# A change to a kernel

A Trainium2 kernel in Tile. Each change is traced through the code before it is run; then its result is given, and at the end why.

## The inputs

From the reference program:

~~~python
kernel_name = 'mk_flamingo_gated_d1_seqx_r2_ee6b0b'
~~~

The reference program's inputs, by name, type and shape:

~~~text
x: float32 [32, 100, 512]
ctx_1024: float32 [32, 722, 512]
mask_BxS2_bk1: bool [32, 722]
g_xattn: float32 [1]
g_ffn: float32 [1]
L0_xattn_W: float32 [512, 512]
L0_xattn_final_v: float32 [1, 512]
L0_ffn_clip_x: float32 [1]
L0_ffn_clip_down: float32 [1]
L0_ffn_w_gate: float32 [1408, 512]
L0_ffn_w_up: float32 [1408, 512]
L0_ffn_w_down: float32 [512, 1408]
~~~

## The kernel

This version passes the check below.

~~~python
import math
from contextlib import ExitStack
from functools import partial
from heapq import heapify, heappop, heappush
from itertools import cycle
from types import GeneratorType
import concourse.bass as bass
import concourse.tile as tile
from concourse import mybir
from concourse.masks import make_identity
from concourse._compat import with_exitstack
F32 = mybir.dt.float32
F32R = mybir.dt.float32r
BF16 = mybir.dt.bfloat16
I32 = mybir.dt.int32
U8 = mybir.dt.uint8
AF = mybir.ActivationFunctionType
ALU = mybir.AluOpType
AX = mybir.AxisListType
PSUM = bass.MemoryType.PSUM
P = 128
B, S, D = 32, 100, 512
S2 = 722
NL = 4
FF = 1408
NFC = D // P
NIC = FF // P
GB = 4
NG = B // GB
NP = B // 2
TB = GB * S
NT = B * S
NTT = NT // P
LN_EPS = 1e-5
QMAX = 127.0
MAGIC = 12582912.0
MASKED = -1e30
NO_SYNC = mybir.DependencyInfo(mybir.DependencyClass.NoSync, mybir.DependencyReason.DATA)
def _plan():
    order = [r for g in range(NG) for r in (g, B // 2 - 1 - g, B // 2 + g, B - 1 - g)]
    caps = []
    for r in order:
        u = (B - r) / (B + 1)
        c = S2 // 4 * (u + 0.75 * math.sqrt(u * (1.0 - u) / (B + 2))) + 1.0
        caps.append(min(S2 // 4, 2 * math.ceil(c / 2)))
    return order, caps
ORDER, CAPS = _plan()
NKG = [sum(CAPS[g * GB : (g + 1) * GB]) for g in range(NG)]
KMAX = max(CAPS)
NX = 16
def run_events(events):
    heap = list(events)
    heapify(heap)
    n = len(heap)
    while heap:
        time, _, fn = heappop(heap)
        gen = fn()
        if not isinstance(gen, GeneratorType):
            continue
        delay = next(gen, None)
        if delay is not None:
            heappush(heap, (time + delay, n, partial(resumed, gen)))
            n += 1
def resumed(gen):
    return gen
def finished(gen):
    while True:
        try:
            next(gen)
        except StopIteration as end:
            return end.value
def first_key(i):
    return sum(CAPS[i // GB * GB : i])
class Common:
    def __init__(self, nc, **kw):
        self.nc = nc
        self.__dict__.update(kw)
    def ln_stats(self, pool, src, mv, b):
        nc = self.nc
        st = pool.tile([S, nc.vector.BN_STATS_DIM], F32, tag="bnst", name=f"bnst{b}")
        nc.vector.bn_stats(st, src)
        nc.vector.bn_aggr(mv[:, b, :], st)
    def ln_rstd(self, mv, rstd, b0, n):
        nc, sl = self.nc, slice(b0, b0 + n)
        nc.gpsimd.tensor_scalar(rstd[:, sl], mv[:, sl, 1], LN_EPS, 1.0, ALU.add, ALU.mult)
        nc.gpsimd.tensor_tensor(rstd[:, sl], rstd[:, sl], self.nhalf[:, :n], ALU.pow)
    def ln_apply(self, dst, src, mv, rstd, b):
        self.nc.vector.tensor_scalar(dst, src, mv[:, b, 0:1], rstd[:, b : b + 1], ALU.subtract, ALU.mult)
    def weight_tile(self, pool, ps, src, row0, width, scale_col, dst, slots=None):
        nc = self.nc
        pieces = [(c, min(D, width - c)) for c in range(0, width, D)]
        name = f"{dst.name}_{row0}"
        ws, wqs, inv = {}, {}, {}
        def load(k):
            c, n = pieces[k]
            ws[k] = next(slots)[:, :n] if slots else pool.tile([P, n], F32, tag="wnat", bufs=4, name=f"wn_{name}_{c}")
            nc.sync.dma_start(out=ws[k], in_=src[row0 : row0 + P, c : c + n])
        def scale():
            big = pool.tile([P, len(pieces)], F32, tag="wbig", name=f"wb_{name}")
            for k in range(len(pieces)):
                nc.vector.tensor_reduce(big[:, k : k + 1], ws[k], AX.X, ALU.max, apply_absolute_value=True)
            if len(pieces) > 1:
                nc.vector.tensor_reduce(big[:, 0:1], big, AX.X, ALU.max)
            nc.vector.tensor_scalar_mul(scale_col, big[:, 0:1], 1.0 / QMAX)
            inv[0] = pool.tile([P, 1], F32, tag="winv", name=f"wi_{name}")
            nc.vector.reciprocal(inv[0], scale_col)
        def quantise(k):
            c, n = pieces[k]
            w = ws.pop(k)
            wqs[k] = pool.tile([P, n], BF16, tag="wq", bufs=4, name=f"wq_{name}_{c}")
            nc.gpsimd.tensor_scalar(w, w, inv[0], MAGIC, ALU.mult, ALU.add)
            nc.gpsimd.tensor_scalar(wqs[k], w, -MAGIC, 1.0, ALU.add, ALU.mult)
        def transpose(k):
            c0, m = pieces[k][0] // P, pieces[k][1] // P
            wq = wqs.pop(k)
            tp = ps.tile([P, m, P], BF16, tag="misc", name=f"wtp_{name}_{c0}")
            for c in range(m):
                nc.tensor.transpose(tp[:, c, :], wq[:, c * P : (c + 1) * P], self.identb)
            yield 0.3
            nc.scalar.copy(dst[:, c0 : c0 + m, row0 : row0 + P], tp)
        return load, scale, [(partial(quantise, k), partial(transpose, k)) for k in range(len(pieces))]
    def start(self, pool):
        self.xs = [t.rearrange("p (j c s) -> p j c s", j=GB, c=NFC) for t in
                   (self.raw_ctx[:, : GB * NFC * S], self.wT.rearrange("p c d -> p (c d)")[:, : GB * NFC * S])]
        tiles = [pool.tile([S, D], F32, name=f"x{n}") for n in range(NX)]
        self.xr = {i: tiles[i % NX] for i in range(B)}
        self.mv1 = pool.tile([S, B, 2], F32, name="mv1")
        self.rstd1 = pool.tile([S, B], F32, name="rstd1")
        self.mv2 = pool.tile([S, B, 2], F32, name="mv2")
        self.rstd2 = pool.tile([S, B], F32, name="rstd2")
    def load_batch(self, i):
        return self.nc.values_load_multi_w_load_instructions(
            self.perm[0:1, i : i + 1], engines=[mybir.EngineType.SP], min_val=0, max_val=B - 1,
            skip_runtime_bounds_check_because="a batch's index, by its rank")
    def batch(self, i):
        if i not in self.regs:
            self.regs[i] = self.load_batch(i)[1][0]
        return self.regs[i]
    def load_x(self, i):
        self.nc.sync.dma_start(out=self.xr[i], in_=self.x[bass.ds(self.batch(i), 1)].rearrange("o p d -> p (o d)"))
    def load_ctx(self, i):
        k0, n = first_key(i) * NFC, CAPS[i] * NFC
        self.nc.sync.dma_start(
            out=self.raw_ctx[:, k0 : k0 + n],
            in_=self.ctx_t[bass.ds(self.batch(i), 1), :, S2 * NFC - n :].rearrange("o p n -> p (o n)"))
    def load_xs(self, g):
        self.nc.sync.dma_start(
            out=self.xs[g % 2], in_=self.xn2_dram[g * GB : (g + 1) * GB].rearrange("j p (c s) -> p j c s", c=NFC))
    def out_scale(self, pool, ps):
        nc = self.nc
        sdp = ps.tile([P, D], F32, tag="misc", name="sdp")
        for c in range(NFC):
            dg = pool.tile([P, P], F32, tag="dg", name=f"dg{c}")
            nc.gpsimd.tensor_scalar(dg, self.ident, self.sd[:, c : c + 1], 1.0, ALU.mult, ALU.mult)
            nc.tensor.matmul(sdp[:, c * P : (c + 1) * P], self.ones, dg, start=True, stop=True)
            yield 0.5
        nc.vector.tensor_scalar_mul(self.oscale, sdp, self.tanh_f)
    def x2_prep(self, pool, ps, xn, i):
        nc = self.nc
        tp = ps.tile([P, NFC, S], F32, tag="misc", name=f"x2tp{i}")
        for c in range(NFC):
            nc.tensor.transpose(tp[:, c, :], xn[:, c * P : (c + 1) * P], self.ident[:S, :S])
        t = pool.tile([P, NFC * S], F32, tag="xs2", name=f"xs2_{i}")
        tp = tp.rearrange("p c s -> p (c s)")
        yield 0.4
        nc.scalar.copy(t, tp)
        nc.vector.tensor_reduce(self.amax[:, i : i + 1], tp, AX.X, ALU.max, apply_absolute_value=True)
        return lambda: nc.sync.dma_start(out=self.xn2_dram[i], in_=t)
    def weight_work(self):
        c = self
        work = [(c.w_gate, i * P, D, c.sg[:, i : i + 1], c.wgT) for i in range(NIC)]
        work += [(c.w_up, i * P, D, c.su[:, i : i + 1], c.wuT) for i in range(NIC)]
        work += [(c.w_down, i * P, FF, c.sd[:, i : i + 1], c.wdT) for i in range(NFC)]
        return work
def general_attention(tc, cm, apool):
    nc = tc.nc
    KC = (S2 + P - 1) // P
    KLAST = S2 - (KC - 1) * P
    NFULL = (KC - 1) * P
    HALVES = ((0, 362), (362, 360))
    with ExitStack() as es:
        p2 = es.enter_context(tc.tile_pool(name="gp2", bufs=2))
        ps_k = es.enter_context(tc.tile_pool(name="gps_k", bufs=2, space=PSUM))
        ps_1 = es.enter_context(tc.tile_pool(name="gps_1", bufs=1, space=PSUM))
        wT = cm.wT
        ctxT, vnat, msk, qT, kT, prob, pv, sums = ({} for _ in range(8))
        xr = cm.xr
        def load_x(g):
            for i in range(g * GB, (g + 1) * GB):
                cm.load_x(i)
        def load_ctx(b):
            v = cm.batch(b)
            c = p2.tile([P, S2 * NFC], F32, tag="ctxT", name=f"gctxT{b}")
            nc.sync.dma_start(out=c, in_=cm.ctx_t[bass.ds(v, 1)].rearrange("o p n -> p (o n)"))
            m = p2.tile([S, S2], U8, tag="mask", name=f"gmask{b}")
            nc.sync.dma_start(out=m, in_=cm.mask[bass.ds(v, 1), :].to_broadcast([S, S2]))
            t = p2.tile([P, KC, D], F32, tag="vnat", name=f"gvnat{b}")
            nc.sync.dma_start(out=t[:, : KC - 1, :],
                              in_=cm.ctx_nat[bass.ds(v, 1), :NFULL, :].rearrange("o (c p) d -> p (o c) d", p=P))
            nc.sync.dma_start(out=t[:KLAST, KC - 1, :],
                              in_=cm.ctx_nat[bass.ds(v, 1), NFULL:, :].rearrange("o p d -> p (o d)"))
            ctxT[b], msk[b], vnat[b] = c.rearrange("p (k c e) -> p k c e", c=NFC, e=2), m, t
        def ln1(g):
            for j in range(GB):
                cm.ln_stats(p2, xr[g * GB + j], cm.mv1, g * GB + j)
            cm.ln_rstd(cm.mv1, cm.rstd1, g * GB, GB)
        def ln2(g):
            cm.ln_rstd(cm.mv2, cm.rstd2, g * GB, GB)
            for j in range(GB):
                b = g * GB + j
                cm.ln_apply(xr[b], xr[b], cm.mv2, cm.rstd2, b)
                finished(cm.x2_prep(p2, ps_1, xr[b], b))()
        def q_pair(pr):
            xnT = p2.tile([P, NFC, 2 * S], F32, tag="xnT", name=f"gxnT{pr}", bufs=1)
            for j in range(2):
                b = 2 * pr + j
                xn = p2.tile([S, D], F32, tag="xn", name=f"gxn{b}")
                cm.ln_apply(xn, xr[b], cm.mv1, cm.rstd1, b)
                tp = ps_1.tile([P, NFC, S], F32, tag="misc", name=f"gxtp{b}")
                for c in range(NFC):
                    nc.tensor.transpose(tp[:, c, :], xn[:, c * P : (c + 1) * P], cm.ident[:S, :S])
                nc.scalar.copy(xnT[:, :, j * S : (j + 1) * S], tp)
            q = p2.tile([P, NL, 2 * S], F32, tag="qT", name=f"gqT{pr}")
            for lp in range(NL // 2):
                qp = ps_1.tile([P, 2, 2 * S], F32, tag="misc", name=f"gqp{pr}_{lp}")
                for k in range(2):
                    l = 2 * lp + k
                    for c in range(NFC):
                        nc.tensor.matmul(qp[:, k, :], wT[:, c, l * P : (l + 1) * P], xnT[:, c, :],
                                         start=(c == 0), stop=(c == NFC - 1))
                for k in range(2):
                    l = 2 * lp + k
                    nc.vector.tensor_scalar(q[:, l, :], qp[:, k, :], 0.0, cm.fv[:, l : l + 1], ALU.max, ALU.mult)
            qT[pr] = q
        def k_proj(b, l):
            k = p2.tile([P, S2], F32, tag="kT", name=f"gkT{b}_{l}", bufs=3)
            for k0, n in HALVES:
                kp = ps_k.tile([P, n], F32, tag="kp", name=f"gkp{b}_{l}_{k0}")
                for c in range(NFC):
                    nc.tensor.matmul(kp, wT[:, c, l * P : (l + 1) * P],
                                     ctxT[b][:, k0 // 2 : (k0 + n) // 2, c, :],
                                     start=(c == 0), stop=(c == NFC - 1))
                if k0 == 0:
                    nc.scalar.activation(k[:, :n], kp, AF.Relu)
                else:
                    nc.vector.tensor_scalar_max(k[:, k0:], kp, 0.0)
            kT[b, l] = k
        def scores(b, l):
            k, pr = kT.pop((b, l)), b // 2
            sp = ps_1.tile([S, 2, 512], F32, tag="sc", name=f"gsc{b}_{l}")
            e = p2.tile([S, S2], F32, tag="prob", name=f"gprob{b}_{l}", bufs=3)
            for a, (k0, n) in enumerate(HALVES):
                nc.tensor.matmul(sp[:, a, :n], qT[pr][:, l, (b % 2) * S : (b % 2 + 1) * S], k[:, k0 : k0 + n],
                                 start=True, stop=True)
            for a, (k0, n) in enumerate(HALVES):
                nc.vector.scalar_tensor_tensor(e[:, k0 : k0 + n], msk[b][:, k0 : k0 + n], MASKED, sp[:, a, :n],
                                               ALU.mult, ALU.add)
            nmax = p2.tile([S, 1], F32, tag="nmax", name=f"gnmax{b}_{l}")
            nc.vector.tensor_reduce(nmax, e, AX.X, ALU.max, negate=True)
            if l == 0:
                sums[b] = p2.tile([S, NL], F32, tag="sums", name=f"gsums{b}")
            nc.scalar.activation(e, e, AF.Exp, bias=nmax, accum_out=sums[b][:, l : l + 1])
            prob[b, l] = e
        def prob_t(b, l):
            e = prob.pop((b, l))
            tp = ps_1.tile([P, 2, 512], F32, tag="pT", name=f"gpT{b}_{l}")
            eT = p2.tile([P, KC, S], F32, tag="eT", name=f"geT{b}_{l}")
            for c in range(KC - 1):
                nc.tensor.transpose(tp[:, 0, c * S : (c + 1) * S], e[:, c * P : (c + 1) * P], cm.ident[:S, :S])
            nc.tensor.transpose(tp[:KLAST, 1, :S], e[:, (KC - 1) * P :], cm.ident[:S, :S])
            nc.vector.tensor_copy(eT[:, : KC - 1, :].rearrange("p c s -> p (c s)"), tp[:, 0, : (KC - 1) * S])
            nc.scalar.copy(eT[:KLAST, KC - 1, :], tp[:KLAST, 1, :S])
            return eT
        def attend(b, l, eT):
            if l == 0:
                pv[b] = ps_1.tile([S, D], F32, tag="pv", name=f"gpv{b}")
            cols = slice(l * P, (l + 1) * P)
            for c in range(KC):
                kc = P if c < KC - 1 else KLAST
                nc.tensor.matmul(pv[b][:, cols], eT[:kc, c, :], vnat[b][:kc, c, cols],
                                 start=(c == 0), stop=(c == KC - 1))
            if l == NL - 1:
                r = p2.tile([S, NL], F32, tag="r", name=f"gr{b}")
                nc.vector.reciprocal(r, sums.pop(b))
                nc.vector.tensor_scalar_mul(r, r, cm.tanh_x[:S])
                for ll in range(NL):
                    cols = slice(ll * P, (ll + 1) * P)
                    nc.vector.scalar_tensor_tensor(xr[b][:, cols], pv[b][:, cols], r[:, ll : ll + 1], xr[b][:, cols],
                                                   ALU.mult, ALU.add)
                nc.sync.dma_start(out=cm.x2_dram[b], in_=xr[b])
                cm.ln_stats(p2, xr[b], cm.mv2, b)
        weights = cm.weight_work()
        load_ctx(0)
        load_x(0)
        load_x(1)
        load_ctx(1)
        ln1(0)
        ln1(1)
        steps = [(b, l) for b in range(B) for l in range(NL)]
        n = len(steps)
        for i in range(n + 2):
            if i < n:
                b, l = steps[i]
                k_proj(b, l)
                if i == 0:
                    q_pair(0)
            eT = prob_t(*steps[i - 2]) if i >= 2 else None
            if 1 <= i <= n:
                scores(*steps[i - 1])
            if i >= 2:
                pb, pl = steps[i - 2]
                attend(pb, pl, eT)
                if pl == NL - 1:
                    if pb + 2 < B:
                        load_ctx(pb + 2)
                    if pb % GB == GB - 1:
                        g = pb // GB
                        ln2(g)
                        if g + 2 < NG:
                            load_x(g + 2)
                            ln1(g + 2)
            if i < n:
                if b % 2 == 1 and l == 1 and b // 2 + 1 < B // 2:
                    q_pair(b // 2 + 1)
                elif weights and b >= 2:
                    load, scale, parts = cm.weight_tile(p2, ps_1, *weights.pop(0))
                    for k in range(len(parts)):
                        load(k)
                    scale()
                    for quantise, transpose in parts:
                        quantise()
                        finished(transpose())
        assert not weights
        finished(cm.out_scale(p2, ps_1))
        cm.load_xs(0)
        cm.load_xs(1)
def short_attention(tc, cm, apool):
    nc = tc.nc
    with ExitStack() as es:
        p2 = es.enter_context(tc.tile_pool(name="w2", bufs=2))
        ps = es.enter_context(tc.tile_pool(name="wps", bufs=2, space=PSUM))
        nmask = p2.tile([B, KMAX], BF16, name="nmask", bufs=1)
        cH, cL, xn1, xT, qT, kT, val, prob, xn2, store, bias = ({} for _ in range(11))
        xr = cm.xr
        raw_ctx = cm.raw_ctx
        nb = apool.tile([S, B], F32, name="nb")
        wH = apool.tile([P, NFC, D], F32R, name="wH")
        wL = apool.tile([P, NFC, D], F32R, name="wL")
        def split_w(l):
            cols = slice(l * P, (l + 1) * P)
            nc.scalar.copy(wH[:, :, cols], cm.wT[:, :, cols])
            yield 0.6
            nc.vector.tensor_tensor(wL[:, :, cols], cm.wT[:, :, cols], wH[:, :, cols].bitcast(F32), ALU.subtract)
        def load_v(i):
            v, val[i] = cm.batch(i), []
            for c in range(chunks(i)):
                t = p2.tile([P, D], F32, tag="v", name=f"v{i}_{c}", bufs=11)
                k0 = S2 - (chunks(i) - c) * P
                nc.sync.dma_start(out=t, in_=cm.ctx_nat[bass.ds(v, 1), k0 : k0 + P, :].rearrange("o p d -> p (o d)"))
                val[i].append(t)
        def chunks(i):
            return (CAPS[i] + P - 1) // P
        def split_ctx(g, each=False):
            cH[g] = p2.tile([P, NFC, NKG[g]], F32R, tag="cH", name=f"cH{g}", bufs=1)
            cL[g] = p2.tile([P, NFC, NKG[g]], F32R, tag="cL", name=f"cL{g}", bufs=1)
            pieces = [(first_key(i), CAPS[i]) for i in range(g * GB, (g + 1) * GB)] if each else [(0, NKG[g])]
            for k0, n in pieces:
                r = raw_ctx[:, k0 * NFC : (k0 + n) * NFC].rearrange("p (k c e) -> p c k e", c=NFC, e=2)
                H, L = (t[g][:, :, k0 : k0 + n].rearrange("p c (k e) -> p c k e", e=2) for t in (cH, cL))
                nc.scalar.copy(H, r)
                yield 0.7 if each else 1.5
                nc.vector.tensor_tensor(L, r, H.bitcast(F32), ALU.subtract)
        def normalise(dst, src, i, rstd):
            nc.scalar.activation(dst, src, AF.Identity, bias=nb[:, i : i + 1], scale=rstd[:, i : i + 1])
        def stats(i, mv, rstd):
            cm.ln_stats(p2, xr[i], mv, i)
            yield 0.7
            cm.ln_rstd(mv, rstd, i, 1)
            nc.gpsimd.tensor_scalar(nb[:, i : i + 1], mv[:, i, 0:1], rstd[:, i : i + 1], -1.0, ALU.mult, ALU.mult)
        def warm_up(n):
            t = ps.tile([P, P], F32, tag="misc", name="warm")
            for _ in range(n):
                nc.tensor.matmul(t, cm.ones, cm.ident, start=True, stop=True)
        def ln1(i):
            return stats(i, cm.mv1, cm.rstd1)
        def x_apply(i):
            xn1[i] = p2.tile([S, D], F32, tag="xn2" if i in (2, 3) else "xn", name=f"xn{i}")
            normalise(xn1[i], xr[i], i, cm.rstd1)
        def x_prep(i):
            g, j = i // GB, i % GB
            if j == 0:
                xT[g] = tuple(p2.tile([P, NFC, TB], F32R, tag=f"xT{n}", name=f"xT{n}{g}", bufs=1) for n in "HL")
            xn = xn1.pop(i)
            tp = ps.tile([P, NFC, S], F32, tag="sc" if i in (2, 3) else "misc", name=f"xtp{i}")
            for c in range(NFC):
                nc.tensor.transpose(tp[:, c, :], xn[:, c * P : (c + 1) * P], cm.ident[:S, :S])
            H, L = (t[:, :, j * S : (j + 1) * S] for t in xT[g])
            yield 0.42
            nc.scalar.copy(H, tp)
            yield 0.42
            nc.vector.tensor_tensor(L, tp, H.bitcast(F32), ALU.subtract)
        def project(dst, l, H, L):
            cols = slice(l * P, (l + 1) * P)
            terms = [(w, t, c) for w, t in ((wH, H), (wL, H), (wH, L)) for c in range(NFC)]
            for n, (w, t, c) in enumerate(terms):
                nc.tensor.matmul(dst, w[:, c, cols], t[:, c, :], start=(n == 0), stop=(n == len(terms) - 1))
        def q_proj(g, l):
            if l == 0:
                qT[g] = p2.tile([P, NL, TB], F32, tag="qT", name=f"qT{g}")
            qp = ps.tile([P, TB], F32, tag="kp", name=f"qp{g}_{l}")
            project(qp, l, *xT[g])
            yield 2.1
            nc.vector.tensor_scalar(qT[g][:, l, :], qp, 0.0, cm.fv[:, l : l + 1], ALU.max, ALU.mult)
        def k_proj(g, l):
            if l == 0:
                kT[g] = p2.tile([P, NL, NKG[g]], F32, tag="kT", name=f"kT{g}")
            kp = ps.tile([P, NKG[g]], F32, tag="kp", name=f"kp{g}_{l}")
            project(kp, l, cH[g], cL[g])
            yield 2.1
            nc.scalar.activation(kT[g][:, l, :], kp, AF.Relu)
        units = [(i, h0, NL // chunks(i)) for i in range(B) for h0 in range(0, NL, NL // chunks(i))]
        of_group = [[n for n, u in enumerate(units) if u[0] // GB == g] for g in range(NG)]
        def scores(n):
            i, h0, nh = units[n]
            g, j, c = i // GB, i % GB, CAPS[i]
            w, k0 = chunks(i) * P, first_key(i)
            sp = ps.tile([S, nh, w], F32, tag="sc", name=f"sc{n}")
            nc.tensor.matmul(sp[:, :, :c], cm.pick[:, i : i + 1].to_broadcast([B, S]),
                             nmask[:, KMAX - c :].rearrange("b (o k) -> b o k", o=1).to_broadcast([B, nh, c]),
                             start=True, stop=False)
            for h in range(nh):
                nc.tensor.matmul(sp[:, h, :c], qT[g][:, h0 + h, j * S : (j + 1) * S], kT[g][:, h0 + h, k0 : k0 + c],
                                 start=False, stop=(h == nh - 1))
            e = p2.tile([S, nh, w], F32, tag="e", name=f"e{n}", bufs=3)
            if c < w:
                nc.gpsimd.memset(e[:, :, : w - c], 0.0)
            yield 0.88
            nmax = p2.tile([S, nh], F32, tag="nmax", name=f"nmax{n}")
            nc.vector.tensor_reduce(nmax, sp[:, :, :c], AX.X, ALU.max, negate=True)
            yield 0.42
            sums = p2.tile([S, nh], F32, tag="sums", name=f"sums{n}", bufs=3)
            for h in range(nh):
                nc.scalar.activation(e[:, h, w - c :], sp[:, h, :c], AF.Exp, bias=nmax[:, h : h + 1],
                                     accum_out=sums[:, h : h + 1])
            prob[n] = e, sums
        def prob_t(n):
            e, sums = prob[n]
            e = e.rearrange("s h k -> s (h k)")
            tp = ps.tile([P, 4, S], F32, tag="pT", name=f"pT{n}", bufs=1)
            for c in range(4):
                nc.tensor.transpose(tp[:, c, :], e[:, c * P : (c + 1) * P], cm.ident[:S, :S])
            eT = p2.tile([P, 4, S], F32, tag="eT", name=f"eT{n}")
            yield 0.35
            nc.scalar.copy(eT, tp)
            r = p2.tile([S, units[n][2], 1], F32, tag="r", name=f"r{n}")
            nc.vector.reciprocal(r[:, :, 0], sums)
            nc.vector.tensor_scalar_mul(r, r, cm.tanh_x[:S])
            prob[n] = eT, r
        def attend(n):
            i, h0, nh = units[n]
            eT, r = prob.pop(n)
            m = chunks(i)
            pv = ps.tile([S, nh, P], F32, tag="pv", name=f"pv{n}", bufs=1)
            for h in range(nh):
                cols = slice((h0 + h) * P, (h0 + h + 1) * P)
                for c in range(m):
                    nc.tensor.matmul(pv[:, h, :], eT[:, h * m + c, :], val[i][c][:, cols],
                                     start=(c == 0), stop=(c == m - 1))
            yield 0.88
            t = p2.tile([S, nh, P], F32, tag="av", name=f"av{n}")
            nc.vector.tensor_tensor(t, pv, r.to_broadcast([S, nh, P]), ALU.mult)
            yield 0.63
            xs = xr[i][:, h0 * P : (h0 + nh) * P]
            nc.gpsimd.tensor_tensor(xs, xs, t.rearrange("s h d -> s (h d)"), ALU.add)
        def ln2(i):
            return stats(i, cm.mv2, cm.rstd2)
        def x2_apply(i):
            xn2[i] = p2.tile([S, D], F32, tag="xn2", name=f"xn2_{i}")
            normalise(xn2[i], xr[i], i, cm.rstd2)
        def x2_prep(i):
            store[i] = yield from cm.x2_prep(p2, ps, xn2.pop(i), i)
        def store_x2(i):
            nc.sync.dma_start(out=cm.x2_dram[i], in_=xr[i])
        def store_xn2(i):
            store.pop(i)()
        ev = []
        def at(time, fn, *a):
            ev.append((time, len(ev), partial(fn, *a)))
        U = 3.5
        starts = [0.0] + [20.0 + 8 * U * g for g in range(NG)]
        nc.vector.tensor_scalar_mul(nmask, cm.mrow[:, S2 - KMAX :], MASKED)
        for g in range(NG):
            t0, t1 = starts[g], starts[g + 1]
            first = GB * g
            if g == 0:
                at(-9.0, warm_up, 10)
                for l in range(NL):
                    at((-8.0, -0.5, 1.0, 1.6)[l], split_w, l)
                at(-7.0, split_ctx, 0, True)
                for j in range(GB):
                    at(-9.0, cm.load_x, j)
                    at(-0.4 + 0.4 * j, ln1, j)
                    at(2.4 + 0.8 * j, x_apply, j)
                    at((3.9, 5.7, 5.8, 5.9)[j], x_prep, j)
                for l in range(NL):
                    at(2.0 * l, k_proj, 0, l)
                    at(7.9 + 2.0 * l, q_proj, 0, l)
            else:
                before = starts[g - 1]
                at(t0 + 0.2, split_ctx, g)
                for l in range(NL):
                    at(t0 + U * l, q_proj, g, l)
                    at(t0 + U * (l + 4), k_proj, g, l)
                for j in range(GB):
                    if g == 1:
                        at(6.0 + 2.0 * j, ln1, first + j)
                        at(13.0 + 1.2 * j, x_apply, first + j)
                        at(14.8 + 1.2 * j, x_prep, first + j)
                    else:
                        at(before + U * (1.0 + 1.0 * j), ln1, first + j)
                        at(before + U * (3.0 + 1.0 * j), x_apply, first + j)
                        at(before + U * (4.1 + 1.0 * j), x_prep, first + j)
            for j in range(GB):
                i = first + j
                if g > 0:
                    at(starts[g - 1] + (-6.0 if g == 1 else U * (-3.5 + j)), cm.load_x, i)
                    at(starts[g - 1] + (0.5 + j if g == 1 else U * (2.0 + 0.3 * j)), cm.load_ctx, i)
                at(t0 + (12.0 + j if g == 0 else U * (3.5 + 1.3 * j)), load_v, i)
            nu = len(of_group[g])
            step = 8 * U / nu if g + 1 < NG else 3.0
            for k, n in enumerate(of_group[g]):
                i = units[n][0]
                t = t1 + 0.3 + step * k
                at(t, scores, n)
                at(t + 4.5, prob_t, n)
                at(t + 8.0, attend, n)
                if k + 1 == nu or units[of_group[g][k + 1]][0] != i:
                    late = 0.0 if g + 1 == NG else 1.0
                    at(t + 10.5 + late, ln2, i)
                    at(t + 13.0 + 2 * late, x2_apply, i)
                    at(t + 15.0 + 4 * late, x2_prep, i)
                    at(t + 12.0 + 2 * late, store_x2, i)
                    at(t + 17.0 + 5 * late, store_xn2, i)
        work = cm.weight_work()
        slots = cycle([cm.wT[:, c, :] for c in range(NFC)])
        t, dt = 4.0, (starts[NG] - 12.0) / sum((w[2] + D - 1) // D for w in work)
        for w in work:
            load, scale, steps = cm.weight_tile(p2, ps, *w, slots=slots)
            for k in range(len(steps)):
                at(t + k * dt, load, k)
            last = t + (len(steps) - 1) * dt
            at(last + 4.0, scale)
            for k, (quantise, transpose) in enumerate(steps):
                at(last + 5.5 + k * dt, quantise)
                at(last + 10.0 + k * dt, transpose)
            t += len(steps) * dt
        at(t + 14.0, cm.out_scale, p2, ps)
        at(starts[NG] + 14.0, cm.load_xs, 0)
        at(starts[NG] + 15.0, cm.load_xs, 1)
        with tc.manual_schedule():
            run_events(ev)
def ffn(tc, cm, es_w):
    with ExitStack() as ctx:
        _ffn(ctx, tc, cm, es_w)
def _ffn(ctx, tc, cm, es_w):
    nc = tc.nc
    ident, ones, nmagic, pmagic, amax = cm.ident, cm.ones, cm.nmagic, cm.pmagic, cm.amax
    sg, su, wgT, wuT, wdT = cm.sg, cm.su, cm.wgT, cm.wuT, cm.wdT
    hpool = ctx.enter_context(tc.tile_pool(name="h", bufs=1))
    h = hpool.tile([P, NIC, NT], F32, name="h")
    hmax = cm.hmax
    def global_scale(ps, parts, sig, k):
        mx, gm, sc, inv = (cm.small[:, 4 * k + j : 4 * k + j + 1] for j in range(4))
        nc.vector.tensor_reduce(mx, parts, AX.X, ALU.max)
        nc.vector.tensor_scalar_mul(cm.diag, ident, mx)
        every = ps.tile([P, P], F32, name=f"every{k}", tag="gs", bufs=1)
        nc.tensor.matmul(every, ones, cm.diag, start=True, stop=True)
        nc.vector.tensor_reduce(gm, every, AX.X, ALU.max)
        nc.vector.tensor_scalar(sc, gm, sig, 1.0 / QMAX, ALU.mult, ALU.mult)
        nc.vector.reciprocal(inv, sc)
        return sc, inv
    def quantise(q, t, inv, on_act, last):
        if on_act:
            nc.scalar.activation(t, t, AF.Identity, bias=pmagic, scale=inv)
        else:
            nc.vector.tensor_scalar(t, t, inv, MAGIC, ALU.mult, ALU.add)
        nc.vector.tensor_scalar(t, t, MAGIC + QMAX, MAGIC - QMAX - 1.0, ALU.min, ALU.max)
        if last is nc.scalar:
            nc.scalar.activation(q, t, AF.Identity, bias=nmagic)
        else:
            last.tensor_scalar(q, t, -MAGIC, 1.0, ALU.add, ALU.mult)
    with tc.tile_pool(name="ffn", bufs=2) as fp, tc.tile_pool(name="ps_f", bufs=3, space=PSUM) as ps_f:
        xq = {}
        def quantise_x(g, parts):
            xq[g] = fp.tile([P, GB, NFC, S], BF16, name=f"xq{g}", tag="xq")
            n = NFC // parts
            for c in range(0, NFC, n):
                quantise(xq[g][:, :, c : c + n, :], cm.xs[g % 2][:, :, c : c + n, :], sx_inv,
                         parts == 1 or c > 0, nc.vector if parts > 1 else nc.gpsimd)
        sx, sx_inv = global_scale(ps_f, amax, cm.sig_x, 0)
        sgx = fp.tile([P, NIC], F32, name="sgx", bufs=1)
        sux = fp.tile([P, NIC], F32, name="sux", bufs=1)
        quantise_x(0, NFC)
        nc.vector.tensor_scalar_mul(sgx, sg, sx)
        nc.vector.tensor_scalar_mul(sux, su, sx)
        for g in range(NG):
            for i in range(NIC):
                gp = ps_f.tile([P, TB], F32, name=f"gp{g}_{i}", tag="gp")
                up = ps_f.tile([P, TB], F32, name=f"up{g}_{i}", tag="up")
                for dst, w in ((gp, wgT), (up, wuT)):
                    for c in range(NFC):
                        nc.tensor.matmul(dst, w[:, c, i * P : (i + 1) * P], xq[g][:, :, c, :],
                                         start=(c == 0), stop=(c == NFC - 1))
                hs = h[:, i, g * TB : (g + 1) * TB]
                sl = fp.tile([P, TB], F32, name=f"sl{g}_{i}", tag="sl")
                nc.scalar.activation(sl, gp, AF.Silu, scale=sgx[:, i : i + 1])
                nc.vector.scalar_tensor_tensor(hs, up, sux[:, i : i + 1], sl, ALU.mult, ALU.mult)
                nc.vector.tensor_reduce(hmax[:, g * NIC + i : g * NIC + i + 1], hs, AX.X, ALU.max,
                                        apply_absolute_value=True)
                if i == 2 and g + 1 < NG:
                    quantise_x(g + 1, 1)
                if i == 4 and g + 2 < NG:
                    cm.load_xs(g + 2)
    es_w.close()
    with tc.tile_pool(name="o", bufs=4) as op, tc.tile_pool(name="ps_o", bufs=4, space=PSUM) as ps_o:
        sh, sh_inv = global_scale(ps_o, hmax, cm.sig_d, 1)
        oscale = cm.oscale
        x2 = {}
        def load2(t):
            x2[t] = op.tile([P, D], F32, name=f"x2_{t}", tag="x2")
            nc.sync.dma_start(out=x2[t], in_=cm.x2_dram.rearrange("b s d -> (b s) d")[t * P : (t + 1) * P, :])
        for t in range(3):
            load2(t)
        stored, reg = [], {}
        for t in range(NTT):
            hs = h[:, :, t * P : (t + 1) * P]
            hq = op.tile([P, NIC, P], BF16, name=f"hq{t}", tag="hq", bufs=3)
            if t == 0:
                for i in range(0, NIC, 3):
                    n = min(3, NIC - i)
                    quantise(hq[:, i : i + n, :], hs[:, i : i + n, :], sh_inv, i > 0, nc.vector)
                nc.gpsimd.tensor_scalar(oscale, oscale, sh, 1.0, ALU.mult, ALU.mult)
            else:
                quantise(hq, hs, sh_inv, t % 2 == 1, nc.scalar)
            if t + 3 < NTT:
                load2(t + 3)
            o = ps_o.tile([P, D], F32, name=f"o{t}", tag="o", bufs=3)
            for i in range(NIC):
                nc.tensor.matmul(o, hq[:, i, :], wdT[:, i, :], start=(i == 0), stop=(i == NIC - 1))
            os = op.tile([P, D], F32, name=f"os{t}", tag="os")
            nc.vector.tensor_tensor(os, o, oscale, ALU.mult)
            nc.gpsimd.tensor_tensor(os, os, x2.pop(t), ALU.add)
            for i in range(t * P // S, ((t + 1) * P - 1) // S + 1):
                if i not in reg:
                    loads, (reg[i],) = cm.load_batch(i)
                    if len(stored) > 4:
                        tc.add_manual_dep(loads[0].ins, stored[-4].name, NO_SYNC, reason="registers are few")
                r0, r1 = max(i * S, t * P), min((i + 1) * S, (t + 1) * P)
                d = nc.sync.dma_start(
                    out=cm.out[bass.ds(reg[i], 1), r0 - i * S : r1 - i * S, :].rearrange("o s d -> s (o d)"),
                    in_=os[r0 - t * P : r1 - t * P, :])
                tc.declare_no_dep(d.ins, group="out", reason="the places of different batches differ")
                tc.add_to_no_dep_group("out", d.ins)
                stored.append(d.ins)
@with_exitstack
def gated_xattn_ffn(ctx: ExitStack, tc: tile.TileContext, x, ctx_nat, ctx_t, mask, plan, g_xattn, g_ffn,
                    w_t, final_v, clip_x, clip_down, w_gate, w_up, w_down, out):
    nc = tc.nc
    const = ctx.enter_context(tc.tile_pool(name="const", bufs=1))
    dram = ctx.enter_context(tc.tile_pool(name="dram", bufs=1, space=bass.MemoryType.DRAM))
    x2_dram = dram.tile([B, S, D], F32, name="x2d", tag="x2d")
    xn2_dram = dram.tile([B, P, NFC * S], F32, name="xn2d", tag="xn2d")
    ident = const.tile([P, P], F32, name="ident")
    identb = const.tile([P, P], BF16, name="identb")
    ones = const.tile([P, P], F32, name="ones")
    nmagic = const.tile([P, 1], F32, name="nmagic")
    pmagic = const.tile([P, 1], F32, name="pmagic")
    nhalf = const.tile([S, GB], F32, name="nhalf")
    amax = const.tile([P, B], F32, name="amax")
    raw = const.tile([P, 4], F32, name="raw")
    act = const.tile([P, 4], F32, name="act")
    tanh_x, tanh_f, sig_x, sig_d = (act[:, j : j + 1] for j in range(4))
    fv = const.tile([P, NL], F32, name="fv")
    sg = const.tile([P, NIC], F32, name="sg")
    su = const.tile([P, NIC], F32, name="su")
    sd = const.tile([P, NFC], F32, name="sd")
    wdT = const.tile([P, NIC, D], BF16, name="wdT")
    wT = const.tile([P, NFC, D], F32, name="wT")
    flag = const.tile([1, 1], I32, name="flag")
    perm = const.tile([1, B], I32, name="perm")
    hmax = const.tile([P, NG * NIC], F32, name="hmax")
    small = const.tile([P, 8], F32, name="small")
    diag = const.tile([P, P], F32, name="diag")
    oscale = const.tile([P, D], F32, name="oscale")
    mrow = const.tile([B, S2], U8, name="mrow")
    pick = const.tile([B, B], BF16, name="pick")
    raw_ctx = const.tile([P, max(NKG) * NFC], F32, name="raw_ctx")
    cm = Common(nc, regs={}, perm=perm, raw_ctx=raw_ctx, ident=ident, identb=identb, ones=ones, nhalf=nhalf, nmagic=nmagic,
                pmagic=pmagic, amax=amax, tanh_x=tanh_x, tanh_f=tanh_f, sig_x=sig_x, sig_d=sig_d, fv=fv, sg=sg, su=su,
                sd=sd, hmax=hmax, small=small, diag=diag, oscale=oscale, wdT=wdT, wT=wT, mrow=mrow, pick=pick, x=x, ctx_nat=ctx_nat, ctx_t=ctx_t, mask=mask,
                w_gate=w_gate, w_up=w_up, w_down=w_down, x2_dram=x2_dram, xn2_dram=xn2_dram, out=out)
    with tc.tile_pool(name="start", bufs=1) as start, tc.tile_pool(name="ps_0", bufs=1, space=PSUM) as ps_0, \
            tc.manual_schedule():
        pl = start.tile([B, 2 * B + 2], F32, name="plan")
        back = start.tile([B, S2], F32, name="back")
        nc.sync.dma_start(out=mrow, in_=mask)
        nc.scalar.dma_start(out=pl, in_=plan)
        for j, src in enumerate((g_xattn, g_ffn, clip_x, clip_down)):
            nc.sync.dma_start(out=raw[:, j : j + 1], in_=src.rearrange("(o n) -> o n", o=1).to_broadcast([P, 1]))
        for l in range(NL):
            nc.scalar.dma_start(out=wT[:, :, l * P : (l + 1) * P],
                                in_=w_t[:, l * P : (l + 1) * P].rearrange("(c p) h -> p c h", p=P))
        nc.sync.dma_start(out=fv, in_=final_v)
        nc.gpsimd.iota(back, [[-1, S2]], base=S2, channel_multiplier=0, allow_small_or_imprecise_dtypes=True)
        make_identity(nc, ident)
        nc.gpsimd.memset(nmagic, -MAGIC)
        nc.gpsimd.memset(pmagic, MAGIC)
        nc.gpsimd.memset(nhalf, -0.5)
        nc.vector.memset(ones, 1.0)
        nc.scalar.activation(act, ones[:, :4], AF.Sigmoid)
        place, caps, index, tie = pl[:, :B], pl[0:1, B : 2 * B], pl[:, 2 * B : 2 * B + 1], pl[:, 2 * B + 1 :]
        keys = start.tile([B, 1], F32, name="keys")
        skey = start.tile([B, 1], F32, name="skey")
        rank = start.tile([B, 1], F32, name="rank")
        sel = start.tile([B, B], F32, name="sel")
        fits = start.tile([1, B], F32, name="fits")
        nc.vector.scalar_tensor_tensor(back, mrow, 0.0, back, ALU.is_equal, ALU.mult)
        nc.vector.tensor_reduce(keys, back, AX.X, ALU.max)
        nc.vector.tensor_scalar(skey, keys, float(B), tie, ALU.mult, ALU.add)
        nc.vector.tensor_scalar_mul(sel, ident[:B, :B], skey)
        krow = ps_0.tile([B, B], F32, name="krow")
        nc.tensor.matmul(krow, ones[:B, :B], sel, start=True, stop=True)
        nc.vector.tensor_scalar(sel, krow, skey, None, ALU.is_gt)
        nc.vector.tensor_reduce(rank, sel, AX.X, ALU.add)
        nc.vector.tensor_scalar(sel, place, rank, None, ALU.is_equal)
        row = ps_0.tile([1, 2, B], F32, name="row")
        nc.tensor.matmul(row[:, 0, :], index, sel, start=True, stop=True)
        nc.tensor.matmul(row[:, 1, :], keys, sel, start=True, stop=True)
        nc.vector.tensor_copy(perm, row[:, 0, :])
        nc.vector.tensor_tensor(fits, row[:, 1, :], caps, ALU.is_le)
        nc.vector.scalar_tensor_tensor(fits, row[:, 1, :], 1.0, fits, ALU.is_ge, ALU.mult)
        nc.vector.tensor_reduce(flag, fits, AX.X, ALU.min)
        nc.vector.tensor_copy(pick, sel)
        nc.vector.tensor_copy(identb, ident)
        nc.scalar.activation(act[:, 2:4], raw[:, 2:4], AF.Sigmoid)
        nc.scalar.activation(act[:, 0:2], raw[:, 0:2], AF.Tanh)
        for i in range(GB):
            cm.load_ctx(i)
    ok = nc.values_load(flag[0:1, 0:1], min_val=0, max_val=1,
                        skip_runtime_bounds_check_because="the least of zeros and ones")
    with tc.If(ok == 1, preferred_fallthrough_block=True) as cond:
        both(tc, cm, short_attention)
    with cond.Else():
        both(tc, cm, general_attention)
def both(tc, cm, attention):
    regs, cm.regs = cm.regs, dict(cm.regs)
    es_w = ExitStack()
    wgu = es_w.enter_context(tc.tile_pool(name="wgu", bufs=1, side="right"))
    cm.wgT = wgu.tile([P, NFC, FF], BF16, name="wgT")
    cm.wuT = wgu.tile([P, NFC, FF], BF16, name="wuT")
    with tc.tile_pool(name="att", bufs=1, side="right") as apool:
        cm.start(apool)
        attention(tc, cm, apool)
    ffn(tc, cm, es_w)
    cm.regs = regs
def kernel(**inputs):
    import numpy as np
    import concourse.bacc as bacc
    from concourse.bass_utils import run_bass_kernel_spmd
    a = {k: np.asarray(v) for k, v in inputs.items()}
    arrays = {
        "x": a["x"],
        "ctx_nat": a["ctx_1024"],
        "ctx_t": a["ctx_1024"].reshape(B, S2 // 2, 2, NFC, P).transpose(0, 4, 1, 3, 2).reshape(B, P, S2 * NFC),
        "mask": a["mask_BxS2_bk1"],
        "plan": np.stack([np.array(ORDER + CAPS + [b, B - 1 - b], np.float32) for b in range(B)]),
        "g_xattn": a["g_xattn"],
        "g_ffn": a["g_ffn"],
        "w_t": a["L0_xattn_W"].T,
        "final_v": a["L0_xattn_final_v"].reshape(NL, P).T,
        "clip_x": a["L0_ffn_clip_x"],
        "clip_down": a["L0_ffn_clip_down"],
        "w_gate": a["L0_ffn_w_gate"],
        "w_up": a["L0_ffn_w_up"],
        "w_down": a["L0_ffn_w_down"],
    }
    nc = bacc.Bacc("TRN2", target_bir_lowering=False, num_devices=1)
    feeds, args = {}, []
    for name, v in arrays.items():
        v = np.ascontiguousarray(v)
        feeds[f"in_{name}_dram"] = v
        args.append(nc.dram_tensor(f"in_{name}_dram", v.shape, mybir.dt.from_np(v.dtype), kind="ExternalInput").ap())
    args.append(nc.dram_tensor("out_0_dram", (B, S, D), F32, kind="ExternalOutput").ap())
    with tile.TileContext(nc) as tc:
        gated_xattn_ffn(tc, *args)
    r = run_bass_kernel_spmd(nc, [feeds], core_ids=[0])
    return r.results[0]["out_0_dram"].reshape(B, S, D)
~~~

## The check

Each version is built for the chip and then run in the instruction-level simulator with its race detector on. The run must end, and the outputs must be finite and agree with the reference within bounds. A version can fail by a data race, a semaphore race, a deadlock, NaN or inf, wrong values, a read of memory that it has not written, or a refusal by the build. The simulator fills memory that was never written with NaN and refuses most reads of bytes that still belong to an earlier tile. Tile gives a tile its slot at its first write; tiles of one tag take their slots in the order in which the code first writes them, while other ready work may be reordered; a deadlock over slots is found when the kernel is built.

## Change 1, to the kernel above

~~~diff
--- before.py
+++ after.py
@@ -155,7 +155,7 @@
             nc.tensor.matmul(sdp[:, c * P : (c + 1) * P], self.ones, dg, start=True, stop=True)
             yield 0.5
         nc.vector.tensor_scalar_mul(self.oscale, sdp, self.tanh_f)
-    def x2_prep(self, pool, ps, xn, i):
+    def x2_prep(self, pool, ps, xn, i, largest=True):
         nc = self.nc
         tp = ps.tile([P, NFC, S], F32, tag="misc", name=f"x2tp{i}")
         for c in range(NFC):
@@ -164,7 +164,8 @@
         tp = tp.rearrange("p c s -> p (c s)")
         yield 0.4
         nc.scalar.copy(t, tp)
-        nc.vector.tensor_reduce(self.amax[:, i : i + 1], tp, AX.X, ALU.max, apply_absolute_value=True)
+        if largest:
+            nc.vector.tensor_reduce(self.amax[:, i : i + 1], tp, AX.X, ALU.max, apply_absolute_value=True)
         return lambda: nc.sync.dma_start(out=self.xn2_dram[i], in_=t)
     def weight_work(self):
         c = self
@@ -418,7 +419,8 @@
             project(kp, l, cH[g], cL[g])
             yield 2.1
             nc.scalar.activation(kT[g][:, l, :], kp, AF.Relu)
-        units = [(i, h0, NL // chunks(i)) for i in range(B) for h0 in range(0, NL, NL // chunks(i))]
+        units = [(i, h0, NL // chunks(i)) for i in range(B - GB) for h0 in range(0, NL, NL // chunks(i))]
+        units += [(i, h0, NL // 2) for h0 in (0, NL // 2) for i in range(B - GB, B)]
         of_group = [[n for n, u in enumerate(units) if u[0] // GB == g] for g in range(NG)]
         def scores(n):
             i, h0, nh = units[n]
@@ -447,11 +449,12 @@
             e, sums = prob[n]
             e = e.rearrange("s h k -> s (h k)")
             tp = ps.tile([P, 4, S], F32, tag="pT", name=f"pT{n}", bufs=1)
-            for c in range(4):
+            m = units[n][2] * chunks(units[n][0])
+            for c in range(m):
                 nc.tensor.transpose(tp[:, c, :], e[:, c * P : (c + 1) * P], cm.ident[:S, :S])
             eT = p2.tile([P, 4, S], F32, tag="eT", name=f"eT{n}")
             yield 0.35
-            nc.scalar.copy(eT, tp)
+            nc.scalar.copy(eT[:, :m, :], tp[:, :m, :])
             r = p2.tile([S, units[n][2], 1], F32, tag="r", name=f"r{n}")
             nc.vector.reciprocal(r[:, :, 0], sums)
             nc.vector.tensor_scalar_mul(r, r, cm.tanh_x[:S])
@@ -467,6 +470,11 @@
                     nc.tensor.matmul(pv[:, h, :], eT[:, h * m + c, :], val[i][c][:, cols],
                                      start=(c == 0), stop=(c == m - 1))
             yield 0.88
+            if i >= B - GB:
+                for h in range(nh):
+                    xs = xr[i][:, (h0 + h) * P : (h0 + h + 1) * P]
+                    nc.vector.scalar_tensor_tensor(xs, pv[:, h, :], r[:, h, :], xs, ALU.mult, ALU.add)
+                return
             t = p2.tile([S, nh, P], F32, tag="av", name=f"av{n}")
             nc.vector.tensor_tensor(t, pv, r.to_broadcast([S, nh, P]), ALU.mult)
             yield 0.63
@@ -476,9 +484,13 @@
             return stats(i, cm.mv2, cm.rstd2)
         def x2_apply(i):
             xn2[i] = p2.tile([S, D], F32, tag="xn2", name=f"xn2_{i}")
-            normalise(xn2[i], xr[i], i, cm.rstd2)
+            if i < B - GB:
+                normalise(xn2[i], xr[i], i, cm.rstd2)
+            else:
+                cm.ln_apply(xn2[i], xr[i], cm.mv2, cm.rstd2, i)
+                nc.vector.tensor_reduce(cm.amax[:S, i : i + 1], xn2[i], AX.X, ALU.max, apply_absolute_value=True)
         def x2_prep(i):
-            store[i] = yield from cm.x2_prep(p2, ps, xn2.pop(i), i)
+            store[i] = yield from cm.x2_prep(p2, ps, xn2.pop(i), i, i < B - GB)
         def store_x2(i):
             nc.sync.dma_start(out=cm.x2_dram[i], in_=xr[i])
         def store_xn2(i):
@@ -486,11 +498,12 @@
         ev = []
         def at(time, fn, *a):
             ev.append((time, len(ev), partial(fn, *a)))
-        U = 3.5
-        starts = [0.0] + [20.0 + 8 * U * g for g in range(NG)]
+        starts = [0.0, 18.5] + [18.5 + 26.0 * g for g in range(1, NG - 1)] + [18.5 + 26.0 * (NG - 2) + 38.0]
         nc.vector.tensor_scalar_mul(nmask, cm.mrow[:, S2 - KMAX :], MASKED)
+        nc.gpsimd.memset(cm.amax[:, B - GB :], 0.0)
         for g in range(NG):
             t0, t1 = starts[g], starts[g + 1]
+            U = (t1 - t0) / 8
             first = GB * g
             if g == 0:
                 at(-9.0, warm_up, 10)
@@ -506,35 +519,35 @@
                     at(2.0 * l, k_proj, 0, l)
                     at(7.9 + 2.0 * l, q_proj, 0, l)
             else:
-                before = starts[g - 1]
-                at(t0 + 0.2, split_ctx, g)
+                before, V = starts[g - 1], (t0 - starts[g - 1]) / 8
+                at(before + (V * 4.1 if g > 1 else 9.0), split_ctx, g)
                 for l in range(NL):
-                    at(t0 + U * l, q_proj, g, l)
-                    at(t0 + U * (l + 4), k_proj, g, l)
+                    last = g + 1 == NG
+                    at(t0 + U * (2 * (l // 2) + l if last else l), k_proj, g, l)
+                    at(t0 + U * (2 * (l // 2) + l + 2 if last else l + 4), q_proj, g, l)
                 for j in range(GB):
-                    if g == 1:
-                        at(6.0 + 2.0 * j, ln1, first + j)
-                        at(13.0 + 1.2 * j, x_apply, first + j)
-                        at(14.8 + 1.2 * j, x_prep, first + j)
-                    else:
-                        at(before + U * (1.0 + 1.0 * j), ln1, first + j)
-                        at(before + U * (3.0 + 1.0 * j), x_apply, first + j)
-                        at(before + U * (4.1 + 1.0 * j), x_prep, first + j)
+                    at(before + V * (3.5 + 0.9 * j), ln1, first + j)
+                    at(t0 + U * (-1.6 + 0.8 * j), x_apply, first + j)
+                    at(t0 + U * (0.2 + 0.9 * j) * (0.5 if last else 1.0), x_prep, first + j)
             for j in range(GB):
                 i = first + j
                 if g > 0:
-                    at(starts[g - 1] + (-6.0 if g == 1 else U * (-3.5 + j)), cm.load_x, i)
-                    at(starts[g - 1] + (0.5 + j if g == 1 else U * (2.0 + 0.3 * j)), cm.load_ctx, i)
-                at(t0 + (12.0 + j if g == 0 else U * (3.5 + 1.3 * j)), load_v, i)
+                    at(starts[g - 1] + (-6.0 if g == 1 else V * (-3.5 + j)), cm.load_x, i)
+                    at(starts[g - 1] + (0.5 + j if g == 1 else V * (0.5 + 0.3 * j)), cm.load_ctx, i)
+                at(t0 + (12.0 + j if g == 0 else U * (3.5 + (0.4 if last else 1.3) * j)), load_v, i)
             nu = len(of_group[g])
-            step = 8 * U / nu if g + 1 < NG else 3.0
             for k, n in enumerate(of_group[g]):
                 i = units[n][0]
-                t = t1 + 0.3 + step * k
+                if g + 2 < NG:
+                    t = t1 + 0.3 + 26.0 / nu * k
+                elif g + 1 < NG:
+                    t = t1 + 0.3 + 3.8 * k
+                else:
+                    t = t1 + (2.6 * (k - 4) if k >= 4 else 4.2 * k - 20.0)
                 at(t, scores, n)
                 at(t + 4.5, prob_t, n)
                 at(t + 8.0, attend, n)
-                if k + 1 == nu or units[of_group[g][k + 1]][0] != i:
+                if i not in (units[m][0] for m in of_group[g][k + 1 :]):
                     late = 0.0 if g + 1 == NG else 1.0
                     at(t + 10.5 + late, ln2, i)
                     at(t + 13.0 + 2 * late, x2_apply, i)
~~~

### Trace

1. Hunks in order.
- `x2_prep` gains `largest`; if false, the `amax` column reduce is skipped.
- `units`: the last four batches are split by heads, two per unit, all four batches for h0=0 and then all four for h0=2.
- `prob_t`: transposes and copies only `m` blocks (tag pT, one bank; tag eT).
- `attend`: for i>=28, adds straight from PSUM `pv` into `xr[i]` on the vector engine.
- `x2_apply`/`x2_prep`: for i>=28, `ln_apply` plus a row maximum into `amax[:S, i]`.
- `starts`, per-group `U`, a gpsimd memset of `amax[:, 28:]`.
- Event times of split_ctx, k_proj, q_proj, ln1, x_apply, x_prep, loads and units move. Tags cH, cL, xT, kp, xn, v, e, sums, eT, r, pv, xn2 are touched in time.

2. Sizes. Group 7 has ranks 7, 8, 23, 24, so CAPS are 148, 144, 62, 56 and chunks are 2, 2, 1, 1. For i=30, nh=2 and w=128: `e` is [100,2,128], m=2, and `prob_t` transposes columns 0..255. Would `attend` read an unwritten eT block? It reads index `h * m + c` with m=1, so 0 and 1, both copied. For i=28, m=4 and the whole tile is written. For older units nh*chunks=4. The front of `e` is covered by the memset when c<w.

3. Direct add: `nc.vector.scalar_tensor_tensor(xs, pv[:, h, :], r[:, h, :], xs, ...)`. One PSUM tensor, one SBUF tensor and a [100,1] SBUF scalar, all from partition 0. The PSUM page permits one PSUM tensor input on VectorE. Legal, and the value equals the old one.

4. `amax`: columns 28..31 now hold per-row maxima on rows 0..99. Who writes rows 100..127? `nc.gpsimd.memset(cm.amax[:, B - GB :], 0.0)` does. `global_scale` takes the maximum over all partitions, so a per-token layout gives the same scalar. The general branch keeps `largest=True`.

5. Times. `starts` has 9 entries: 0, 18.5, 44.5, ..., 148.5, 174.5, 212.5. U is 3.25 for groups 1..6 and 4.75 for group 7. `last` and `V` are set only when g>0 and used only then, so no name is missing.

6. cH/cL, bufs=1: `split_ctx(1)` at 9.0, after k_proj(0,3) at 6.0. `split_ctx(g)` at before+13.3, after k_proj(g-1,3) at before+9.75. raw_ctx loads for g start at before+1.6, after the split of g-1. These close on order.

7. Projections: q_proj(g,0) at t0+13; x_prep(g,3) ends by t0+10.3. Group 7: x_prep ends near 182.2, q_proj(7,0) at 184.0. Scores with h0=0 start at 192.5; q_proj(7,1) writes at 190.85. Scores with h0=2 start at 212.5; q_proj(7,3) writes at 209.85. kT[7] is first written at 176.6, after group 5's last scores at about 170.5. All written before read.

8. Tag xn, bufs=2. x_apply for g>=1 is at t0+U*(-1.6, -0.8, 0, 0.8); x_prep at t0+U*(0.2, 1.1, 2.0, 2.9). The third tile is written at t0, while the first tile's transposes are emitted at t0+0.65. Three live tiles on two slots. Is it a cycle? The writer is the scalar engine and the reader the tensor engine. On per-engine order the scalar engine waits while the tensor engine passes k_proj(g,0) and scores, which need nothing later from the scalar engine. Under one total order it would be a deadlock; per engine it is a stall.

9. Units of group 6: ranks 6, 9, 22, 25 have caps 154, 138, 68, 50, so chunks 2, 2, 1, 1 and six units. Times 174.8 + 3.8k: 174.8, 178.6, 182.4, 186.2, 190.0, 193.8. Group 7 starts at `4.2 * k - 20.0`: 192.5, 196.7, 200.9, 205.1. So unit (7,0) lands between (6,4) and (6,5).

10. Tag e, bufs=3: (6,4) 190.0 to 194.5, (7,0) 192.5 to 197.0, (6,5) 193.8 to 198.3. Three live, three slots. (7,1) at 196.7 takes the slot of (6,4). sums, bufs=3, is likewise fine. pv, one slot: 198.0–198.88, 200.5–201.38, 201.8–202.68, disjoint.

11. Tag r, default bufs=2. It is first written by `nc.vector.reciprocal(r[:, :, 0], sums)` at t+4.85. It is last read in `attend` after `yield 0.88`, at t+8.88.
- (6,4): written 194.85, read 198.88 by `nc.vector.tensor_tensor(t, pv, r.to_broadcast(...))`.
- (7,0): written 197.35, read 201.38.
- (6,5): written 198.65.

At 198.65 both slots are held: (6,4) has its read still to come at 198.88, and (7,0) is live. The blocked reciprocal and the read that would free the slot are both vector instructions, and the reciprocal is emitted first. With emitted order kept on that engine, the reciprocal waits for an instruction behind it.

12. Can the order change? The events run inside `with tc.manual_schedule():`, whose internals are not printed. Its use around a hand-timed event list indicates that emitted order is kept. If ready work could pass the blocked reciprocal, neither step 8 nor 11 would close a cycle.

13. In steady units of step 5.2 or 4.33, r lives 4.03, so at most two are live. At group 7's tail, step 2.6, the next-but-one write comes 5.2 later, fine. Only the 192.5/193.8 interleave gives three.

14. Other tags. v, bufs=11: group 7 loads from 191.1, after the first batch of group 6 is done at 186.6, so 10 are live at most. xn2: batches 25, 26, 27 hold 201.2–205.2, 205–209, 208.8–212.8, two live. xs2 lives 2.6. Weight slots: 4 dt = 23.6 against 17.3 held. misc: near 126.2 three are live (weight 126.04–126.34, xtp from 126.075, x2tp at 126.2), but the releaser is the scalar copy on another engine, so a stall.

15. Weighing. Values, operands and written bytes close. What stands is slot rotation: r on two slots with three live tiles, writer and releasing reader both on the vector engine in the wrong order, and xn in every later group. The build would meet this as a slot cycle. The doubt is how strictly the hand schedule is kept. The forecast is a deadlock found at build.

Verdict before the run: it deadlocks (chance of passing: 30 in 100).

### Result

The version deadlocked.

~~~text
DeadlockException: Deadlock detected!
Tile r36_3937 (needed by I-3938, InstReciprocal from kernel.py::459) is waiting for a slot of tag 'r' of pool 'w2' (bufs=2); all of that tag's slots are held by r35_3851, r37_3886.
Tile pv37_3945 (needed by I-3946, InstMatmult from kernel.py::470) is waiting for a slot of tag 'pv' of pool 'wps' (bufs=1); all of that tag's slots are held by pv35_3903.
If the tiles on a line above must be live at the same time, raise bufs= for their tag or give some of them another tag.
  line 807, in kernel: with tile.TileContext(nc) as tc:
~~~

## Trying a fix

Step 11 found it: `r35`, `r37` and `r36` are its tiles of (6,4), (7,0) and (6,5). Its reciprocal at 198.65 is the waiting I-3938. `pv35`, held until 198.88 behind that instruction, explains the `pv37` line. A third `r` slot keeps the interleave.

~~~diff
--- before.py
+++ after.py
@@ -456,5 +456,5 @@
             yield 0.35
             nc.scalar.copy(eT[:, :m, :], tp[:, :m, :])
-            r = p2.tile([S, units[n][2], 1], F32, tag="r", name=f"r{n}")
+            r = p2.tile([S, units[n][2], 1], F32, tag="r", name=f"r{n}", bufs=3)
             nc.vector.reciprocal(r[:, :, 0], sums)
             nc.vector.tensor_scalar_mul(r, r, cm.tanh_x[:S])
~~~

`r36` takes the third slot at 198.65, so the vector engine reaches the read at 198.88 and `pv35` is released before `pv37` at 200.5. The next tile, `r38` at 201.55, finds the slots of `r35` and `r37` free. The extra slot holds at most 16 bytes per partition before padding. Later tails of `e`, `eT`, `pv`, `xn2` and `misc` rotate in order by the event times. A hidden fault in the untried tail remains the main risk. Chance of passing: 84 in 100.

The patched version passed the check.

The run confirms that a third `r` slot clears this deadlock and that none follows in the tail; the patched version was not run on a chip. It cures the fault for the check and adds no order. It gives up no overlap and no part of the change, only the memory of one small slot. The start times of groups 6 and 7 are another place to mend.

## Why change 1 failed

The rule is slot rotation under the emitted order of `tc.manual_schedule()`: a write may not wait for a slot whose releasing read is issued behind it on the same engine, or depends through other engines on an instruction issued behind it there. That call's internals are not printed, but the runs agree with it. Before the change, unit starts rose across groups and writes of `r` two units apart were at least 6.0 apart, against a life of 4.03, so two slots sufficed.

On a chip. The build stops while the instructions are being ordered, so no program exists and nothing reaches a chip.

The trace in hindsight. The forecast of the trace was right, and step 11 decided it: its times recount correctly.

Step 15 is false in listing as standing "xn in every later group". Step 8 had found a stall, with a scalar writer and a tensor reader, and the message names only `r` and `pv`, at a point past group 7's third `x_apply` at 174.5. The patched version keeps that overlap and passes. Step 8's `x_prep` times are also wrong for group 7, where the factor 0.5 halves the offset: with U = 4.75 the first is at t0+0.475, not t0+0.65, still after the third `x_apply`.

Step 12 rested on unprinted internals of `manual_schedule`; the result supports its reading that a blocked vector instruction is not passed.

To carry over. When hand-timed event streams of two groups are retimed, merge their start times at the seam and count live tiles per tag against bufs. For an excess tile, check whether the read that frees its slot is in the waiting write's own instruction or is issued behind it on the same engine, or needs, through other engines, that write or an instruction issued behind it; if neither holds, the wait is only a stall.
